# A change to a kernel

A Trainium2 kernel in raw Bass for eight cores. Each change is traced through the code before it is run; then its result is given, and at the end why.

## The inputs

From the reference program:

~~~python
kernel_name = 'mk_seq_postln_d1_jaxref_1024_c1c411'
~~~

The reference program's inputs, by name, type and shape, before any split over the cores:

~~~text
L0_attn_hidden_states: float32 [4, 4096, 1024]
L0_attn_Wq: float32 [256, 1024]
L0_attn_Wk: float32 [256, 1024]
L0_attn_Wv: float32 [1024, 1024]
L0_attn_Wo: float32 [1024, 1024]
L0_attn_gamma: float32 [16]
L0_attn_beta: float32 [16]
L0_ffn_Wp1: float32 [1024, 128]
L0_ffn_bp1: float32 [128]
L0_ffn_Wp2: float32 [128, 8]
L0_ffn_bp2: float32 [8]
L0_ffn_W1: float32 [8, 1024, 2048]
L0_ffn_b1: float32 [8, 2048]
L0_ffn_W2: float32 [8, 2048, 1024]
L0_ffn_b2: float32 [8, 1024]
L0_ffn_Wo: float32 [1024, 1024]
L0_ffn_bo: float32 [1024]
~~~

## The kernel

This version passes the check below. Parts that the changes do not touch are left out, as marked.

~~~python
import numpy as np
import concourse.bass as bass
import concourse.mybir as mybir
from concourse.bass_utils import run_bass_kernel_spmd
from contextlib import ExitStack
F32 = mybir.dt.float32
BF16 = mybir.dt.bfloat16
I32 = mybir.dt.int32
AF = mybir.ActivationFunctionType
ALU = mybir.AluOpType
AX = mybir.AxisListType
B, T, D = 4, 4096, 1024
H, FD, HD = 16, 16, 64
F = 2048
E = 8
NAV = 128
EPS_LN = 1e-5
EPS_Z = 1e-10
NO = 16
NX = 6
VW = 65
POS = [4 * ((c // 2) % 4) + 2 * (c // 8) + c % 2 for c in range(H)]
HEAD = [POS.index(p) for p in range(H)]
C_SC, C_ME, C_MO, C_M, C_OMM, C_EPS, C_EPS4 = 0, 1, 2, 3, 4, 5, 6
C_M8, C_GB, C_XL, C_WP2, C_BP1, C_BP2, C_B1, C_B2 = 8, 268, 300, 308, 316, 317, 325, 341
C_E8, C_ONE, C_N = 349, 357, 485
T_ORDER = [("kq", 0), ("qfT", 0), ("qfT", 1), ("kq", 1), ("rt", 0)]
for _i in range(NO):
    T_ORDER += [("kq", _i + 2)] if _i + 2 < NO else []
    T_ORDER += [("oT", _i)]
    T_ORDER += [("qfT", 2 * _i + 2)] if _i + 1 < NO else []
    T_ORDER += [("rt", {1: 2, 2: 4, 3: 6}[_i])] if _i in (1, 2, 3) else []
    T_ORDER += [("qfT", 2 * _i + 3)] if _i + 1 < NO else []
    T_ORDER += [("rt", {0: 1, 1: 3, 2: 5}[_i])] if _i in (0, 1, 2) else []
    T_ORDER += [("x1T", _i - 12)] if _i >= 12 else []
T_AT = {u: n for n, u in enumerate(T_ORDER)}
NT = len(T_ORDER)
def p_o(i, half):
    return half if i == 0 else 3 * i + 1 + half
def p_wo(i):
    return 3 * i + 6 if i < NO - 1 else 49
def p_out(i):
    return 50 + i
def g_h(st, ft):
    return 28 * st + ft
def g_x1T(st, tc):
    return 28 * st + 16 + tc
def g_r(st, dt):
    return 28 * st + (20 if st < 3 else 16) + dt
SEMS = ("iota setup cst wo wo2_0 wo2_1 qf_last one wkc wqc qk_ps v_ps st_ps sq var std cr v kf pre pre8 stot "
        "sfree qf8 eo eoz xlb t_ps t s_ps s p_ps p qf mask var1 std1 rstd1 x1 wp rt1 rt2 rt3 rt4 rt5 idx bias "
        "w2 g_ps g bo xb var2 std2 rstd2 y st0 st1 m0 wk0 wk1 wk2 wk3 wq0 wq1 wq2 wq3 wv0 wv1 wv2 wv3 "
        "x0 x1b x2 x3 x4 x5 xr0 xr1 xr2 w1").split()
def build_nc():
    nc = bass.Bass("TRN2", target_bir_lowering=False)
    d = {}
    for name, shape in [
        ("xo", [NO, 128, 1024]), ("xw", [NO, 128, 1024]), ("xres", [T // 2, D]), ("xl", [128, 8]),
        ("cmask", [1, 1]), ("wq", [128, 2048]), ("wk", [128, 2048]), ("wv", [128, 8192]), ("wo", [128, 8192]),
        ("gamma", [1, FD]), ("beta", [1, FD]),
        ("wp1", [128, 1024]), ("bp1", [128, 1]), ("wp2", [NAV, E]), ("bp2", [1, E]),
        ("W1", [E * 1024, F]), ("W2", [E * F, D]), ("b1", [E * 128, 16]), ("b2", [E * 128, 8]),
        ("wo2", [128, 8192]), ("bo", [1, D]),
    ]:
        d[name] = nc.dram_tensor(name, shape, F32, kind="ExternalInput").ap()
    out_h = nc.dram_tensor("out", [T // 2, D], F32, kind="ExternalOutput").ap()
    with ExitStack() as stack:
        en = stack.enter_context
        WP = en(nc.sbuf_tensor("wproj", [128, 18432], BF16))
        WO = en(nc.sbuf_tensor("wo_h", [128, 8192], BF16))
        VX = en(nc.sbuf_tensor("vx", [128, NO * 1040], BF16))
        XN = en(nc.sbuf_tensor("xn", [128, NO * 768], BF16))
        PRE = en(nc.sbuf_tensor("pre", [128, NO * 1300], BF16))
        FQ = en(nc.sbuf_tensor("feat", [128, 2 * 2176], BF16))
        QFT = en(nc.sbuf_tensor("qfT", [128, 2 * 2048], BF16))
        KQ = en(nc.sbuf_tensor("kq", [128, 2 * 896], BF16))
        ATT = en(nc.sbuf_tensor("att", [128, 2 * 2048], BF16))
        XR = en(nc.sbuf_tensor("xr", [128, 3 * 1024], F32))
        OSB = en(nc.sbuf_tensor("osb", [128, 2 * 1024], BF16))
        OT0 = en(nc.sbuf_tensor("oT", [128, 1024], BF16))
        X1T = en(nc.sbuf_tensor("x1T", [128, 4096], BF16))
        CF = en(nc.sbuf_tensor("cf", [128, C_N], F32))
        ident = en(nc.sbuf_tensor("ident", [128, 128], BF16))
        one = en(nc.sbuf_tensor("one", [128, 1], BF16))
        io = en(nc.sbuf_tensor("io", [128, 48], I32))
        tmp = en(nc.sbuf_tensor("tmp", [128, 64], F32))
        st = en(nc.sbuf_tensor("st", [128, 128], F32))
        rtf = en(nc.sbuf_tensor("rtf", [128, 256], F32))
        rtb = en(nc.sbuf_tensor("rtb", [128, 48], BF16))
        idx = en(nc.sbuf_tensor("idx", [128, 32], I32))
        p01 = en(nc.psum_tensor("p01", [128, 1024], F32))
        p23 = en(nc.psum_tensor("p23", [128, 1024], F32))
        p45 = en(nc.psum_tensor("p45", [128, 1024], F32))
        p67 = en(nc.psum_tensor("p67", [128, 1024], F32))
        s = {nm: en(nc.semaphore("s_" + nm)) for nm in SEMS}
        blk = en(nc.Block())
        wqk3 = WP[:, 0:4096].rearrange("p (k n) -> p k n", n=512)
# ... lines 98 to 100 left out
        HSB = WO
# ... lines 102 to 104 left out
        OT = [OT0[:], XN[:, 9728:10752]]
# ... lines 106 to 111 left out
        RT = XN[:, 8192:12288]
        kf = [FQ[:, 2176 * i:2176 * (i + 1)] for i in range(2)]
        XB = FQ[:, 0:4096].bitcast(F32)
        soth = QFT[:, 0:2600].bitcast(F32)
        YO = QFT[:, 0:4096].bitcast(F32)
# ... lines 117 to 120 left out
        WP1 = WP[:, 16384:18432].bitcast(F32)
        qfl8 = OSB[0:1, 0:128]
        xnl = OSB[0:1, 128:512]
        stf = X1T[:, 0:2600].bitcast(F32)
        STOT = X1T[:, 2600:3900]
        olast = OSB[0:1, 1024:2048]
        iod = X1T[:, 0:256].bitcast(I32)
        att = [ATT[:, 2048 * i:2048 * (i + 1)] for i in range(2)]
        BO = WP[:, 16384:18432].bitcast(F32)
# ... lines 130 to 143 left out
        gb = sb + tb
        xsem = [s[n] for n in ("x0", "x1b", "x2", "x3", "x4", "x5")]
        def stcol(pos):
            return p01[:, (pos // 7) * 512 + (pos % 7) * 65:][:, 0:65] if pos < 14 else sthi[:, (pos - 14) * 65:][:, 0:65]
        def window(a, off, dims):
            return bass.AP(a.tensor, a.offset + off, [[a.ap[0][0], a.ap[0][1]]] + dims)
        @blk.gpsimd
        def _(eng):
# ... lines 152 to 156 left out
            def load_x(ci):
                if ci >= NX:
                    eng.wait_ge(s["v_ps"], 2 * (ci - NX) + 2)
                src = d["xo"][ci] if ci < NO else d["xw"][ci - NO]
                eng.dma_start(xt[ci % NX], src).then_inc(xsem[ci % NX], 16)
            def own_rows(j):
                eng.wait_ge(s["pre"], j + 1)
                if j == 0:
                    eng.wait_ge(s["setup"], 1)
                eng.tensor_tensor(pre[j][:, 1040:1300], pre[j][:, 1040:1300], mask8, ALU.mult).then_inc(s["pre8"], 1)
# ... lines 167 to 179 left out
            def even_odd(i):
                x4 = xe[i % 2].rearrange("p (b a g f) -> p b a g f", a=2, g=8, f=16)
                q4 = xn[i][:, 0:256].rearrange("p (b g f) -> p b g f", g=8, f=16)
                if i >= 2:
                    eng.wait_ge(s["t_ps"], T_AT["kq", i - 2] + 1)
                if i == 0:
                    eng.wait_ge(s["kf"], 2 * NO)
                for a in range(2):
                    ins = eng.tensor_copy(x4[:, :, a, a::2, :], q4[:, :, a::2, :])
                ins.then_inc(s["eo"], 1)
            def masks(i, u0):
                for u in (u0, u0 + 1):
                    eng.wait_ge(s["s"], 4 * i + u + 1)
                    a4 = att[i % 2][:, 512 * u:512 * (u + 1)]
                    eng.affine_select(a4, a4, pattern=[[0, 4], [1, 128]], compare_op=ALU.is_ge, fill=0.0,
                                      base=0, channel_multiplier=-1).then_inc(s["mask"], 1)
            def load_w1(k):
                eng.indirect_dma_start(W1E[:, 2048 * k:2048 * (k + 1)], None, d["W1"],
                                       bass.IndirectOffsetOnAxis(ap=idx[:, k:k + 1], axis=0)).then_inc(s["w1"], 16)
            def load_w2(f):
                eng.wait_ge(s["p_ps"], p_o((2048 * (f + 1) - 1) // 2600, 1) + 1)
                eng.indirect_dma_start(W2E[:, 1024 * f:1024 * (f + 1)], None, d["W2"],
                                       bass.IndirectOffsetOnAxis(ap=idx[:, 8 + f:9 + f], axis=0)).then_inc(s["w2"], 16)
# ... lines 203 to 208 left out
            for i in range(NO):
# ... lines 210 to 222 left out
                    load_w1(2 * i - 7)
                if i in (9, 10, 11, 12):
                    for f in range(3 * (i - 9), 3 * (i - 9) + 3):
                        load_w2(f)
                if i == 13:
                    for f in range(12, 14):
                        load_w2(f)
                if i == 14:
                    for f in range(14, 16):
                        load_w2(f)
                    eng.wait_ge(s["t_ps"], T_AT["kq", 10] + 1)
                    eng.dma_start(WO2[:, 0:4096], d["wo2"][:, 0:4096]).then_inc(s["wo2_0"], 16)
                    eng.dma_start(WO2[:, 4096:8192], d["wo2"][:, 4096:8192]).then_inc(s["wo2_1"], 16)
            eng.wait_ge(s["bo"], 1)
            eng.wait_ge(s["t_ps"], T_AT["qfT", 2 * NO - 1] + 1)
            for i in range(NO):
                eng.wait_ge(s["x1"], i + 1)
                if i >= 2:
                    eng.wait_ge(s["var2"], i - 1)
                eng.tensor_tensor(XB[:, 1024 * (i % 2):1024 * (i % 2 + 1)], vx[i][:, 0:1024], BO,
                                  ALU.add).then_inc(s["xb"], 1)
        @blk.sync
        def _(eng):
            for j in range(4):
                eng.dma_start(wstage[0][:, 512 * j:512 * (j + 1)],
                              d["wk"][:, 512 * j:512 * (j + 1)]).then_inc(s["wk%d" % j], 16)
            for off, nm, n in ((C_GB, "gamma", 16), (C_GB + 16, "beta", 16), (C_M, "cmask", 1), (C_BP2, "bp2", 8)):
                eng.dma_start(CF[:, off:off + n], d[nm].broadcast_to([128, n])).then_inc(s["cst"], 16)
            for off, nm, n in ((C_XL, "xl", 8), (C_WP2, "wp2", 8), (C_BP1, "bp1", 1)):
                eng.dma_start(CF[:, off:off + n], d[nm]).then_inc(s["cst"], 16)
            for j in range(4):
                eng.dma_start(wstage[1][:, 512 * j:512 * (j + 1)],
                              d["wq"][:, 512 * j:512 * (j + 1)]).then_inc(s["wq%d" % j], 16)
            eng.wait_ge(s["v_ps"], 4 * NO)
            eng.dma_start(WP1, d["wp1"]).then_inc(s["wp"], 16)
            for i in range(NO):
                if i == 2:
                    eng.wait_ge(s["t_ps"], T_AT["rt", 0] + 1)
                if i == 6:
                    eng.wait_ge(s["t_ps"], T_AT["rt", 5] + 1)
                    eng.dma_start(BO, d["bo"].broadcast_to([128, D])).then_inc(s["m0"], 16)
                if i >= 3:
                    eng.wait_ge(s["x1"], i - 2)
                eng.dma_start(xr[i % 3], d["xres"][128 * i:128 * (i + 1), :]).then_inc(s["xr%d" % (i % 3)], 16)
            for i in range(NO):
                eng.wait_ge(s["y"], i + 1)
                eng.dma_start(out_h[128 * i:128 * (i + 1), :],
                              YO[:, 1024 * (i % 2):1024 * (i % 2 + 1)]).then_inc(s["st%d" % (i % 2)], 16)
            eng.wait_ge(s["st0"], 8 * 16)
            eng.wait_ge(s["st1"], 8 * 16)
        @blk.tensor
        def _(eng):
            def project(ci):
                x = xt[ci % NX]
                eng.wait_ge(xsem[ci % NX], 16 * (ci // NX + 1))
                if ci == 0:
                    eng.wait_ge(s["wkc"], 4)
                if ci == NO:
                    eng.wait_ge(s["wqc"], 4)
                if ci >= 2:
                    eng.wait_ge(s["cr"], ci - 1)
                c0 = 256 if ci < NO else 0
                for k in range(8):
                    ins = eng.matmul(qkb[ci % 2][:, c0:512], x[:, 128 * k:128 * (k + 1)], wqk3[:, k, c0:512],
                                     start=(k == 0), stop=(k == 7))
                ins.then_inc(s["qk_ps"], 1)
                for w in range(2):
                    n = 2 * ci + w
                    if n >= 3:
                        eng.wait_ge(s["v"], n - 2)
                    for k in range(8):
                        if n == 0 and k % 2 == 0:
                            eng.wait_ge(s["wv%d" % (k // 2)], 16)
                        ins = eng.matmul(vb[n % 3], x[:, 128 * k:128 * (k + 1)], wv3[:, k, 512 * w:512 * (w + 1)],
                                         start=(k == 0), stop=(k == 7))
                    ins.then_inc(s["v_ps"], 1)
            def state(ci):
                v = vx[ci % NO]
                f = kf[ci % 2]
                eng.wait_ge(s["kf"], ci + 1)
                eng.wait_ge(s["v"], 2 * ci + 2)
                if ci == 0:
                    eng.wait_ge(s["one"], 1)
                if ci >= NO:
                    eng.wait_ge(s["pre"], ci - NO + 1)
                for pos in range(H):
                    c = HEAD[pos]
                    eng.matmul(stcol(pos), f[:, 128 * c:128 * (c + 1)], v[:, VW * pos:VW * (pos + 1)],
                               start=(ci == 0 and pos in (0, 7, 14)), stop=False, skip_group_check=True)
# ... lines 312 to 326 left out
            state(2 * NO - 1)
            def tuse(name, i):
                n = T_AT[name, i]
                if n >= 2:
                    eng.wait_ge(s["t"], n - 1)
                return tb[n % 2]
            def kq(i):
                t = tuse("kq", i).bitcast(BF16)
                eng.wait_ge(s["qf8"], i + 1)
                eng.wait_ge(s["eo"], i + 1)
                for b in range(2):
                    eng.transpose(t[:, 128 * b:128 * (b + 1)], xn[i][:, 256 + 128 * b:384 + 128 * b], ident[:])
                for b in range(4):
                    eng.transpose(t[:, 256 + 128 * b:384 + 128 * b], xe[i % 2][:, 128 * b:128 * (b + 1)], ident[:])
                eng.transpose(t[:, 768:896], kf[i % 2][:, 2048:2176], ident[:]).then_inc(s["t_ps"], 1)
            def qfT(i, half):
                t = tuse("qfT", 2 * i + half).bitcast(BF16)
                eng.wait_ge(s["qf"], i + 1)
                for p in range(8):
                    c = HEAD[8 * half + p]
                    ins = eng.transpose(t[:, 128 * p:128 * (p + 1)], kf[i % 2][:, 128 * c:128 * (c + 1)], ident[:])
                ins.then_inc(s["t_ps"], 1)
            def scores(i, u):
                n = 4 * i + u
                if u == 0:
                    eng.wait_ge(s["t"], T_AT["kq", i] + 1)
                if n >= 2:
                    eng.wait_ge(s["s"], n - 1)
                for b in range(2):
                    ins = eng.matmul(sb[n % 2][:, 256 * b:256 * (b + 1)], kT[i % 2][32 * u:32 * (u + 1), 128 * b:128 * (b + 1)],
                                     qeo[i % 2][32 * u:32 * (u + 1), 256 * b:256 * (b + 1)], start=True, stop=True,
                                     skip_group_check=True, tile_position=(32 * u, 0))
                ins.then_inc(s["s_ps"], 1)
            def output(i, half):
                n = p_o(i, half)
                if n >= 2:
                    eng.wait_ge(s["p"], n - 1)
                else:
                    eng.wait_ge(s["sfree"], 1)
                eng.wait_ge(s["t"], T_AT["qfT", 2 * i + half] + 1)
                if half == 0:
                    eng.wait_ge(s["pre8"], i + 1)
                bank = pp[n % 2]
                for u in (2 * half, 2 * half + 1):
                    o = bank[:, 512 * (u % 2):512 * (u % 2) + 260]
                    for j in range(4):
                        pos = 4 * u + j
                        eng.matmul(o[:, 65 * j:65 * (j + 1)], QFT[:, 2048 * (i % 2) + 128 * pos:2048 * (i % 2) + 128 * (pos + 1)],
                                   pre[i][:, 65 * pos:65 * (pos + 1)], start=(j == 0), stop=False, skip_group_check=True)
                for u in (2 * half, 2 * half + 1):
                    o = bank[:, 512 * (u % 2):512 * (u % 2) + 260]
                    eng.matmul(o, qf8T[i % 2][32 * u:32 * (u + 1), :], pre[i][32 * u:32 * (u + 1), 1040:1300],
                               start=False, stop=False, skip_group_check=True, tile_position=(32 * u, 0))
                for u in (2 * half, 2 * half + 1):
                    o = bank[:, 512 * (u % 2):512 * (u % 2) + 260]
                    eng.wait_ge(s["mask"], 4 * i + u + 1)
                    for j in range(4):
                        pos = 4 * u + j
                        ins = eng.matmul(o[:, 65 * j:65 * (j + 1)], att[i % 2][:, 128 * pos - 0:128 * (pos + 1)],
                                         vx[i][:, 65 * pos:65 * (pos + 1)], start=False, stop=(j == 3), skip_group_check=True)
                ins.then_inc(s["p_ps"], 1)
            def oT(i):
                t = tuse("oT", i).bitcast(BF16)
                eng.wait_ge(s["p"], p_o(i, 1) + 1)
                for k in range(8):
                    ins = eng.transpose(t[:, 128 * k:128 * (k + 1)], OSB[:, 1024 * (i % 2) + 128 * k:1024 * (i % 2) + 128 * (k + 1)],
                                        ident[:])
                ins.then_inc(s["t_ps"], 1)
            def wo(i, w):
                n = p_wo(i)
                if w == 0:
                    eng.wait_ge(s["p"], n - 1)
                    eng.wait_ge(s["t"], T_AT["oT", i] + 1)
                for k in range(8):
                    ins = eng.matmul(pp[n % 2][:, 512 * w:512 * (w + 1)], OT[i % 2][:, 128 * k:128 * (k + 1)],
                                     WO[:, 1024 * k + 512 * w:1024 * k + 512 * (w + 1)], start=(k == 0), stop=(k == 7))
                if w == 1:
                    ins.then_inc(s["p_ps"], 1)
            def x1T(t, i):
                eng.wait_ge(s["x1"], i + 1)
                for k in range(8):
                    ins = eng.transpose(t[:, 128 * k:128 * (k + 1)], vx[i][:, 128 * k:128 * (k + 1)], ident[:])
                return ins
            def router(n):
                if n == 0:
                    t = tuse("rt", 0)
                    eng.wait_ge(s["qf_last"], 1)
                    for c in range(17):
                        src = qfl[:, 128 * c:128 * (c + 1)] if c < 16 else qfl8
                        ins = eng.matmul(t[:, c:c + 1], src, one[0:1, 0:1], start=True, stop=True)
                    ins.then_inc(s["t_ps"], 1)
                    return
                t = tuse("rt", n)
                if n == 1:
                    eng.wait_ge(s["p"], 4)
                    for k in range(8):
                        ins = eng.matmul(t[:, k:k + 1], olast[:, 128 * k:128 * (k + 1)], one[0:1, 0:1], start=True, stop=True)
                elif n == 2:
                    eng.wait_ge(s["t"], T_AT["rt", 1] + 1)
                    for m in range(8):
                        for k in range(8):
                            ins = eng.matmul(t[:, m:m + 1], WO[:, 1024 * k + 128 * m:1024 * k + 128 * (m + 1)],
                                             rtb[:, 32 + k:33 + k], start=(k == 0), stop=(k == 7))
                elif n == 3:
                    eng.wait_ge(s["rt1"], 1)
                    ins = eng.matmul(t[:, 0:1], onesf, rtf[:, 16:17], start=True, stop=True)
                elif n == 4:
                    eng.wait_ge(s["rt2"], 1)
                    ins = eng.matmul(t[:, 0:1], onesf, rtf[:, 34:35], start=True, stop=True)
                elif n == 5:
                    eng.wait_ge(s["rt3"], 1)
                    for k in range(8):
                        ins = eng.matmul(t[:, 0:1], WP1[:, 128 * k:128 * (k + 1)], rtf[:, 40 + k:41 + k],
                                         start=(k == 0), stop=(k == 7))
                else:
                    eng.wait_ge(s["t"], T_AT["rt", 5] + 1)
                    ins = eng.matmul(t[:, 0:8], rtf[:, 64:192], CF[:, C_WP2:C_WP2 + 8], start=True, stop=True)
                ins.then_inc(s["t_ps"], 1)
            def router_out(half):
                if half == 0:
                    eng.wait_ge(s["stot"], 1)
                    eng.wait_ge(s["t"], T_AT["rt", 0] + 1)
                eng.wait_ge(s["p"], half + 1)
                bank = pp[half]
                for u in (2 * half, 2 * half + 1):
                    o = bank[0:1, 512 * (u % 2):512 * (u % 2) + 260]
                    for j in range(4):
                        pos = 4 * u + j
                        c = HEAD[pos]
                        eng.matmul(o[:, 65 * j:65 * (j + 1)], rtb[:, 8 + c:9 + c], STOT[:, 65 * pos:65 * (pos + 1)],
                                   start=(j == 0), stop=False, skip_group_check=True)
                    ins = eng.matmul(o, rtb[32 * u:32 * (u + 1), 24:25], STOT[32 * u:32 * (u + 1), 1040:1300],
                                     start=False, stop=True, skip_group_check=True, tile_position=(32 * u, 0))
                ins.then_inc(s["p_ps"], 1)
            eng.wait_ge(s["v"], 4 * NO)
            eng.wait_ge(s["cr"], 2 * NO + 1)
            kq(0)
            scores(0, 0)
            scores(0, 1)
            qfT(0, 0)
            qfT(0, 1)
            scores(0, 2)
            scores(0, 3)
            kq(1)
            router(0)
            eng.wait_ge(s["wo"], 16)
            for i in range(NO):
                output(i, 0)
                output(i, 1)
                if i + 2 < NO:
                    kq(i + 2)
                if i + 1 < NO:
                    scores(i + 1, 0)
                    scores(i + 1, 1)
                if i == 0:
                    router_out(0)
                    router_out(1)
                else:
                    wo(i - 1, 0)
                oT(i)
                if i + 1 < NO:
                    qfT(i + 1, 0)
                    scores(i + 1, 2)
                    scores(i + 1, 3)
                if i in (1, 2, 3):
                    router(2 * i)
                if i > 0:
                    wo(i - 1, 1)
                if i + 1 < NO:
                    qfT(i + 1, 1)
                if i in (0, 1, 2):
                    router(2 * i + 1)
                if i >= 12:
                    x1T(tuse("x1T", i - 12).bitcast(BF16), i - 12).then_inc(s["t_ps"], 1)
            wo(NO - 1, 0)
            wo(NO - 1, 1)
            x1t3 = X1T[:].rearrange("p (k t) -> p k t", t=512)
            def guse(n):
                if n >= 4:
                    eng.wait_ge(s["g"], n - 3)
                return gb[n % 4]
            eng.wait_ge(s["t"], NT)
            eng.wait_ge(s["s"], 4 * NO)
            eng.wait_ge(s["w1"], 8 * 16)
            for sc in range(4):
                if sc > 0:
                    eng.wait_ge(s["g"], g_x1T(sc - 1, 3) + 1)
                for ft in range(16):
                    g = guse(g_h(sc, ft))
                    for k in range(8):
                        ins = eng.matmul(g, W1E[:, 2048 * k + 128 * ft:2048 * k + 128 * (ft + 1)], x1t3[:, k, :],
                                         start=(k == 0), stop=(k == 7))
                    ins.then_inc(s["g_ps"], 1)
                if sc < 3:
                    for tc in range(4):
                        g = guse(g_x1T(sc, tc))
                        x1T(g.bitcast(BF16), 4 * sc + 4 + tc).then_inc(s["g_ps"], 1)
                if sc == 0:
                    eng.wait_ge(s["w2"], 16 * 16)
                for dt in range(8):
                    g = guse(g_r(sc, dt))
                    for f in range(16):
                        if dt == 0:
                            eng.wait_ge(s["g"], g_h(sc, f) + 1)
# ... lines 531 to 533 left out
                for tc in range(4):
                    n = p_out(4 * sc + tc)
                    eng.wait_ge(s["p"], n - 1)
                    for w in range(2):
                        for k in range(8):
# ... lines 539 to 542 left out
                            ins = eng.matmul(pp[n % 2][:, 512 * w:512 * (w + 1)], RT[:, 512 * k + 128 * tc:512 * k + 128 * (tc + 1)],
                                             WO2[:, 1024 * k + 512 * w:1024 * k + 512 * (w + 1)], start=(k == 0), stop=(k == 7))
                    ins.then_inc(s["p_ps"], 1)
        @blk.scalar
        def _(eng):
            def project(ci):
# ... lines 549 to 553 left out
                for w in range(2):
# ... lines 555 to 558 left out
                    v3 = vx[ci % NO].rearrange("p (h c) -> p h c", c=VW)
                    eng.copy(v3[:, 8 * w:8 * (w + 1), 0:64],
                             vb[n % 3].rearrange("p (h c) -> p h c", c=64)).then_inc(s["v"], 1)
                eng.wait_ge(s["var"], ci + 1)
                eng.activation(tmp[:, c0 // 16:32], st[:, 32 + c0 // 16:64], AF.Sqrt, bias=CF[:, C_EPS:C_EPS + 1],
                               scale=1.0 / 16).then_inc(s["std"], 1)
            def prefix(j):
                eng.wait_ge(s["st_ps"], NO + j)
                lo = p01[:].rearrange("p (a n) -> p a n", n=512)[:, :, 0:455]
                if j == 0:
                    eng.copy(soth[:, 0:910].rearrange("p (a n) -> p a n", n=455), lo)
                    eng.copy(soth[:, 910:1300], sthi)
                    eng.drain()
                    eng.activation(lo, lo, AF.Identity, scale=CF[:, C_M:C_M + 1])
                    eng.activation(sthi, sthi, AF.Identity, scale=CF[:, C_M:C_M + 1])
                    eng.drain()
                sc = CF[:, C_SC:C_SC + 1]
                eng.activation(pre[j][:, 0:910].rearrange("p (a n) -> p a n", n=455), lo, AF.Identity, scale=sc)
                eng.activation(pre[j][:, 910:1300], sthi, AF.Identity, scale=sc).then_inc(s["pre"], 1)
            eng.wait_ge(s["setup"], 1)
            for ci in range(2 * NO):
                project(ci)
                if ci > NO:
                    prefix(ci - NO - 1)
            eng.wait_ge(s["qk_ps"], 2 * NO + 1)
            eng.activation(sqb[0:1, 0:256], qkb[0][0:1, 0:256], AF.Square).then_inc(s["sq"], 1)
            prefix(NO - 1)
            eng.wait_ge(s["var"], 2 * NO + 1)
            eng.activation(tmp[0:1, 0:16], st[0:1, 32:48], AF.Sqrt, bias=CF[0:1, C_EPS:C_EPS + 1],
                           scale=1.0 / 16).then_inc(s["std"], 1)
            def tuse(name, i):
                n = T_AT[name, i]
                eng.wait_ge(s["t_ps"], n + 1)
                return tb[n % 2]
            def kq(i):
                t = tuse("kq", i).bitcast(BF16)
                if i >= 2:
                    eng.wait_ge(s["p_ps"], p_o(i - 2, 1) + 1)
                eng.copy(KQ[:, 896 * (i % 2):896 * (i % 2 + 1)], t[:, 0:896]).then_inc(s["t"], 1)
            def qfT(i, half):
                t = tuse("qfT", 2 * i + half).bitcast(BF16)
                if i == 0:
                    eng.wait_ge(s["sfree"], 1)
                if i >= 2:
                    eng.wait_ge(s["p_ps"], p_o(i - 2, half) + 1)
                eng.copy(QFT[:, 2048 * (i % 2) + 1024 * half:2048 * (i % 2) + 1024 * (half + 1)], t).then_inc(s["t"], 1)
            def scores(i, u):
                n = 4 * i + u
                eng.wait_ge(s["s_ps"], n + 1)
                if i >= 2:
                    eng.wait_ge(s["p_ps"], p_o(i - 2, u // 2) + 1)
                eng.activation(att[i % 2][:, 512 * u:512 * (u + 1)], sb[n % 2], AF.Square, scale=0.25).then_inc(s["s"], 1)
            def oT(i):
                t = tuse("oT", i).bitcast(BF16)
                if i >= 2:
                    eng.wait_ge(s["p_ps"], p_wo(i - 2) + 1)
                eng.copy(OT[i % 2], t).then_inc(s["t"], 1)
            def x1T(t, tc):
                return eng.copy(X1T[:].rearrange("p (k t) -> p k t", t=512)[:, :, 128 * tc:128 * (tc + 1)],
                                t.rearrange("p (k t) -> p k t", t=128))
            def std1(i):
                eng.wait_ge(s["var1"], i + 1)
                o = 8 * (i % 2)
                eng.activation(st[:, o + 2:o + 3], st[:, o + 1:o + 2], AF.Sqrt, bias=CF[:, C_EPS:C_EPS + 1],
                               scale=1.0).then_inc(s["std1"], 1)
            def norm1(i):
                o = 8 * (i % 2)
                eng.wait_ge(s["rstd1"], i + 1)
                eng.activation(vx[i][:, 0:1024], xr[i % 3], AF.Identity, bias=st[:, o + 4:o + 5],
                               scale=st[:, o + 3:o + 4]).then_inc(s["x1"], 1)
            def router(n):
                t = tuse("rt", n)
                if n == 0:
                    eng.copy(rtb[:, 8:25], t[:, 0:17]).then_inc(s["t"], 1)
                elif n == 1:
                    eng.copy(rtb[:, 32:40], t[:, 0:8]).then_inc(s["t"], 1)
                elif n == 2:
                    eng.copy(rtf[:, 0:8], t[:, 0:8]).then_inc(s["t"], 1)
                elif n == 3:
                    eng.activation(rtf[:, 17:18], t[:, 0:1], AF.Copy, bias=0.0, scale=1.0 / D).then_inc(s["t"], 1)
                elif n == 4:
                    eng.activation(rtf[:, 35:36], t[:, 0:1], AF.Sqrt, bias=CF[:, C_EPS:C_EPS + 1],
                                   scale=1.0 / D).then_inc(s["t"], 1)
                elif n == 5:
                    eng.activation(rtf[:, 64:192], t[:, 0:1].broadcast_to([128, 128]), AF.Gelu,
                                   bias=CF[:, C_BP1:C_BP1 + 1]).then_inc(s["t"], 1)
                else:
                    eng.copy(rtf[:, 200:208], t[:, 0:8]).then_inc(s["t"], 1)
            kq(0)
            scores(0, 0)
            scores(0, 1)
            qfT(0, 0)
            qfT(0, 1)
            scores(0, 2)
            scores(0, 3)
            kq(1)
            router(0)
            for i in range(NO):
                if i + 2 < NO:
                    kq(i + 2)
                if i + 1 < NO:
                    scores(i + 1, 0)
                    scores(i + 1, 1)
                if i >= 3:
                    norm1(i - 3)
                oT(i)
                if i + 1 < NO:
                    qfT(i + 1, 0)
                    scores(i + 1, 2)
                    scores(i + 1, 3)
                if i >= 2:
                    std1(i - 2)
                if i in (1, 2, 3):
                    router(2 * i)
                if i + 1 < NO:
                    qfT(i + 1, 1)
                if i in (0, 1, 2):
                    router(2 * i + 1)
                if i >= 12:
                    x1T(tuse("x1T", i - 12).bitcast(BF16), i - 12).then_inc(s["t"], 1)
            norm1(NO - 3)
            def gwait(n):
                eng.wait_ge(s["g_ps"], n + 1)
                return gb[n % 4]
            eng.wait_ge(s["bias"], 32)
            for sc in range(4):
                for ft in range(16):
                    g = gwait(g_h(sc, ft))
                    if sc == 0 and ft == 0:
                        eng.wait_ge(s["p_ps"], p_wo(NO - 1) + 1)
                    eng.activation(HSB[:, 512 * ft:512 * (ft + 1)], g, AF.Gelu,
                                   bias=CF[:, C_B1 + ft:C_B1 + ft + 1]).then_inc(s["g"], 1)
                    if sc == 0 and ft == 3:
                        std1(NO - 2)
                        std1(NO - 1)
                        norm1(NO - 2)
                        norm1(NO - 1)
                if sc < 3:
                    for tc in range(4):
                        x1T(gwait(g_x1T(sc, tc)).bitcast(BF16), tc).then_inc(s["g"], 1)
                for dt in range(8):
                    g = gwait(g_r(sc, dt))
                    eng.activation(RT[:, 512 * dt:512 * (dt + 1)], g, AF.Identity,
                                   bias=CF[:, C_B2 + dt:C_B2 + dt + 1]).then_inc(s["g"], 1)
                for n in range(4 * sc - 1 if sc > 0 else 0, 4 * sc + 3 if sc < 3 else NO):
                    o = 8 * (n % 2)
                    eng.wait_ge(s["var2"], n + 1)
                    eng.activation(st[:, o + 2:o + 3], st[:, o + 1:o + 2], AF.Sqrt, bias=CF[:, C_EPS4:C_EPS4 + 1],
                                   scale=1.0).then_inc(s["std2"], 1)
                    if n >= 2:
# ... lines 709 to 713 left out
        def _(eng):
            eng.wait_ge(s["iota"], 1)
            eng.tensor_scalar(ident[:], iod, 0, None, ALU.is_equal)
            eng.memset(one[:], 1.0)
            eng.memset(onesf, 1.0)
# ... lines 719 to 740 left out
            def center(src, c0, j, done):
                w3 = src[:, 512 * j:512 * (j + 1)].rearrange("p (g f) -> p g f", f=16)
                eng.reduce_sum(st[:, 96:128].unsqueeze(2), w3, axis=AX.X)
                eng.drain()
                eng.tensor_scalar(st[:, 64:96], st[:, 96:128], 1.0 / 16, None, ALU.mult)
                eng.drain()
                eng.tensor_tensor(wqk3[:, 2 * j:2 * j + 2, c0:c0 + 256].rearrange("p k (h f) -> p k h f", f=16),
                                  w3.rearrange("p (k h) f -> p k h f", k=2),
                                  st[:, 64:96].rearrange("p (k h) -> p k h", k=2).unsqueeze(3).broadcast_to([128, 2, 16, 16]),
                                  ALU.subtract).then_inc(done, 1)
# ... lines 751 to 756 left out
            def var(ci, P, c0, c1):
                g0, g1 = c0 // 16, c1 // 16
                eng.wait_ge(s["sq"], ci + 1)
                if ci >= 1:
                    eng.wait_ge(s["std"], ci)
                eng.reduce_sum(st[0:P, 32 + g0:32 + g1].unsqueeze(2),
                               sqb[0:P, c0:c1].rearrange("p (g f) -> p g f", f=16), axis=AX.X).then_inc(s["var"], 1)
# ... lines 764 to 778 left out
            def shift(dst, P, c0, c1):
                eng.tensor_tensor(dst, cgb[0:P, c0:c1].rearrange("p (g f) -> p g f", f=16),
                                  bet[0:P].unsqueeze(1).broadcast_to([P, 16, 16]), ALU.add)
            def wrap(x):
                x3 = x.rearrange("p (g f) -> p g f", f=24)
                eng.drain()
                eng.tensor_copy(x3[:, :, 16:24], x3[:, :, 0:8])
                eng.drain()
            def small_features(dst8, x):
                for b in range(2):
                    ins = eng.tensor_tensor(window(dst8, 16 * b, [[32, 4], [8, 2], [1, 8]]),
                                            window(x, 192 * b, [[48, 4], [24, 2], [1, 8]]),
                                            window(x, 192 * b + 8, [[48, 4], [24, 2], [1, 8]]), ALU.mult)
                return ins
            def main_features(dst, x):
                return eng.tensor_tensor(dst.rearrange("p (h d i) -> p h d i", d=8, i=16),
                                         window(x, 0, [[24, 16], [0, 8], [1, 16]]),
                                         window(x, 0, [[24, 16], [1, 8], [1, 16]]), ALU.mult)
            def key_features(ci):
                k3 = kx[ci % 2].rearrange("p (g f) -> p g f", f=24)[:, :, 0:16]
                shift(k3, 128, 256, 512)
                if ci >= NO:
                    shift(xn[ci - NO][:, 0:256].rearrange("p (g f) -> p g f", f=16), 128, 0, 256)
                wrap(kx[ci % 2])
                if ci >= NO:
                    eng.tensor_copy(xn[ci - NO][:, 256:512].rearrange("p (g f) -> p g f", f=16), k3)
                if ci >= 2:
                    eng.wait_ge(s["st_ps"], ci - 1)
                small_features(kf[ci % 2][:, 2048:2176], kx[ci % 2])
                main_features(kf[ci % 2][:, 0:2048], kx[ci % 2]).then_inc(s["kf"], 1)
# ... lines 809 to 818 left out
            def query_small(i):
                if i >= 2:
                    eng.wait_ge(s["t_ps"], T_AT["kq", i - 2] + 1)
                eng.tensor_copy(qx[i % 2].rearrange("p (g f) -> p g f", f=24)[:, :, 0:16],
                                xn[i][:, 0:256].rearrange("p (g f) -> p g f", f=16))
                wrap(qx[i % 2])
                small_features(kf[i % 2][:, 2048:2176], qx[i % 2]).then_inc(s["qf8"], 1)
            def query_features(i):
                if i >= 2:
                    eng.wait_ge(s["t_ps"], T_AT["qfT", 2 * (i - 2) + 1] + 1)
                main_features(kf[i % 2][:, 0:2048], qx[i % 2]).then_inc(s["qf"], 1)
            eng.wait_ge(s["st_ps"], 2 * NO - 1)
# ... lines 831 to 853 left out
            def divide(bank, P, dst, n):
                o4 = bank[0:P].rearrange("p (a n) -> p a n", n=512)[:, :, 0:260].rearrange("p a (j c) -> p a j c", c=65)
                z4 = tmp[0:P, 0:8].rearrange("p (a j) -> p a j", j=4).unsqueeze(3)
                r4 = tmp[0:P, 8:16].rearrange("p (a j) -> p a j", j=4).unsqueeze(3)
                eng.wait_ge(s["p_ps"], n + 1)
                eng.tensor_scalar(z4, o4[:, :, :, 64:65], EPS_Z, None, ALU.add)
                eng.drain()
                eng.reciprocal(r4, z4)
                eng.drain()
                eng.tensor_tensor(dst.rearrange("p (a j c) -> p a j c", j=4, c=64), o4[:, :, :, 0:64],
                                  r4.broadcast_to([P, 2, 4, 64]), ALU.mult).then_inc(s["p"], 1)
                eng.drain()
            def residual(i):
                n = p_wo(i)
                y = xr[i % 3]
                eng.wait_ge(s["p_ps"], n + 1)
                eng.wait_ge(s["xr%d" % (i % 3)], 16 * (i // 3 + 1))
                eng.tensor_tensor(y, y, pp[n % 2][:], ALU.add).then_inc(s["p"], 1)
            def var1(i):
                o = 8 * (i % 2)
                y = xr[i % 3]
                eng.bn_stats(st[:, 16:22], y[:, 0:512])
                eng.bn_stats(st[:, 22:28], y[:, 512:1024])
                eng.drain()
                if i >= 2:
                    eng.wait_ge(s["x1"], i - 1)
                eng.bn_aggr(st[:, o:o + 2], st[:, 16:28]).then_inc(s["var1"], 1)
            def rstd1(i):
                o = 8 * (i % 2)
                eng.wait_ge(s["std1"], i + 1)
                eng.reciprocal(st[:, o + 3:o + 4], st[:, o + 2:o + 3])
                eng.drain()
                eng.scalar_tensor_tensor(st[:, o + 4:o + 5], st[:, o:o + 1], -1.0, st[:, o + 3:o + 4],
                                         ALU.mult, ALU.mult).then_inc(s["rstd1"], 1)
            def router(n):
                if n == 2:
                    eng.wait_ge(s["t"], T_AT["rt", 2] + 1)
                    eng.tensor_tensor(rtf[:, 8:16], rtf[:, 0:8], CF[:, C_XL:C_XL + 8], ALU.add)
                    eng.drain()
                    eng.reduce_sum(rtf[:, 16:17], rtf[:, 8:16], axis=AX.X).then_inc(s["rt1"], 1)
                elif n == 3:
                    eng.wait_ge(s["t"], T_AT["rt", 3] + 1)
                    eng.tensor_scalar(rtf[:, 18:26], rtf[:, 8:16], rtf[:, 17:18], None, ALU.subtract)
                    eng.drain()
                    eng.tensor_tensor(rtf[:, 26:34], rtf[:, 18:26], rtf[:, 18:26], ALU.mult)
                    eng.drain()
                    eng.reduce_sum(rtf[:, 34:35], rtf[:, 26:34], axis=AX.X).then_inc(s["rt2"], 1)
                elif n == 4:
                    eng.wait_ge(s["t"], T_AT["rt", 4] + 1)
                    eng.wait_ge(s["wp"], 16)
                    eng.reciprocal(rtf[:, 36:37], rtf[:, 35:36])
                    eng.drain()
                    eng.tensor_scalar(rtf[:, 40:48], rtf[:, 18:26], rtf[:, 36:37], None, ALU.mult).then_inc(s["rt3"], 1)
                else:
                    eng.wait_ge(s["t"], T_AT["rt", 6] + 1)
                    eng.tensor_tensor(rtf[:, 208:216], rtf[:, 200:208], CF[:, C_BP2:C_BP2 + 8], ALU.add)
                    eng.drain()
                    eng.tensor_reduce(rtf[:, 216:217], rtf[:, 208:216], axis=AX.X, op=ALU.max)
                    eng.drain()
                    eng.tensor_scalar(rtf[:, 224:232], rtf[:, 208:216], rtf[:, 216:217], None, ALU.is_ge)
                    eng.drain()
                    eng.scalar_tensor_tensor(rtf[:, 232:240], rtf[:, 224:232], -8.0, CF[:, C_E8:C_E8 + 8], ALU.mult, ALU.add)
                    eng.drain()
                    eng.tensor_reduce(rtf[:, 217:218], rtf[:, 232:240], axis=AX.X, op=ALU.min)
                    eng.drain()
                    eng.tensor_scalar(rtf[:, 218:219], rtf[:, 217:218], 1024.0, None, ALU.mult)
                    eng.tensor_scalar(rtf[:, 219:220], rtf[:, 217:218], 2048.0, None, ALU.mult)
                    eng.tensor_scalar(rtf[:, 220:221], rtf[:, 217:218], 128.0, None, ALU.mult)
                    eng.drain()
                    eng.tensor_scalar(idx[:, 0:8], io[:, 16:24], rtf[:, 218:219], None, ALU.add)
                    eng.tensor_scalar(idx[:, 8:24], io[:, 24:40], rtf[:, 219:220], None, ALU.add)
                    eng.tensor_scalar(idx[:, 24:25], io[:, 0:1], rtf[:, 220:221], None, ALU.add)
                    eng.drain().then_inc(s["idx"], 1)
            for i in range(NO):
                if i >= 2:
                    residual(i - 2)
                for half in range(2):
                    divide(pp[p_o(i, half) % 2], 128, OSB[:, 1024 * (i % 2) + 512 * half:1024 * (i % 2) + 512 * (half + 1)],
                           p_o(i, half))
                if i == 0:
                    divide(pp[0], 1, olast[:, 0:512], 2)
                    divide(pp[1], 1, olast[:, 512:1024], 3)
                if i >= 3:
                    rstd1(i - 3)
                if i + 2 < NO:
                    query_features(i + 2)
                if i == 10:
                    eng.wait_ge(s["m0"], 16)
                    eng.tensor_scalar(BO, BO, 0.15, None, ALU.mult).then_inc(s["bo"], 1)
                if i == 2:
                    router(3)
                if i >= 2:
                    var1(i - 2)
                if i in (1, 2, 3):
                    router(2 * i)
                if i + 3 < NO:
                    query_small(i + 3)
            rstd1(NO - 3)
            for i in (NO - 2, NO - 1):
                residual(i)
                eng.drain()
                var1(i)
            rstd1(NO - 2)
            rstd1(NO - 1)
            def rstd2(n):
                o = 8 * (n % 2)
                eng.wait_ge(s["std2"], n + 1)
                eng.reciprocal(st[:, o + 3:o + 4], st[:, o + 2:o + 3])
                eng.drain()
                eng.scalar_tensor_tensor(st[:, o + 4:o + 5], st[:, o:o + 1], -1.0, st[:, o + 3:o + 4],
                                         ALU.mult, ALU.mult).then_inc(s["rstd2"], 1)
            for i in range(NO):
                o = 8 * (i % 2)
                y = xr[i % 3]
                n = p_out(i)
                if i == 0:
                    eng.wait_ge(s["x1"], NO)
                elif i % 4 == 0:
                    rstd2(i - 1)
                if i >= 3:
                    eng.wait_ge(s["y"], i - 2)
                eng.wait_ge(s["p_ps"], n + 1)
                eng.wait_ge(s["xb"], i + 1)
                eng.scalar_tensor_tensor(y, pp[n % 2][:], 0.15, XB[:, 1024 * (i % 2):1024 * (i % 2 + 1)],
# ... lines 978 to 988 left out
_NC_CACHE = []
def kernel(**inputs):
    X = np.asarray(inputs["L0_attn_hidden_states"], dtype=np.float32)
# ... lines 992 to 1007 left out
    def rows(w):
        return np.ascontiguousarray(w.reshape(8, 128, -1).transpose(1, 0, 2).reshape(128, -1))
# ... lines 1010 to 1021 left out
    def chunks(x):
        return np.ascontiguousarray(x.reshape(NO, 128, 8, 128).transpose(0, 3, 2, 1).reshape(NO, 128, 1024))
# ... lines 1024 to 1045 left out
~~~

## The check

Each version is built for the chip and then run in the instruction-level simulator with its race detector on. The run must end, and the outputs must be finite and agree with the reference within bounds. A version can fail by a data race, a semaphore race, a deadlock, NaN or inf, wrong values, a read of memory that it has not written, or a refusal by the build. The simulator fills memory that was never written with NaN and refuses most reads of bytes that still belong to an earlier tile.

## Change 1, to the kernel above

~~~diff
--- before.py
+++ after.py
@@ -27,7 +27,6 @@
 T_ORDER = [("kq", 0), ("qfT", 0), ("qfT", 1), ("kq", 1), ("rt", 0)]
 for _i in range(NO):
     T_ORDER += [("kq", _i + 2)] if _i + 2 < NO else []
-    T_ORDER += [("oT", _i)]
     T_ORDER += [("qfT", 2 * _i + 2)] if _i + 1 < NO else []
     T_ORDER += [("rt", {1: 2, 2: 4, 3: 6}[_i])] if _i in (1, 2, 3) else []
     T_ORDER += [("qfT", 2 * _i + 3)] if _i + 1 < NO else []
@@ -50,7 +49,7 @@
 SEMS = ("iota setup cst wo wo2_0 wo2_1 qf_last one wkc wqc qk_ps v_ps st_ps sq var std cr v kf pre pre8 stot "
         "sfree qf8 eo eoz xlb t_ps t s_ps s p_ps p qf mask var1 std1 rstd1 x1 wp rt1 rt2 rt3 rt4 rt5 idx bias "
         "w2 g_ps g bo xb var2 std2 rstd2 y st0 st1 m0 wk0 wk1 wk2 wk3 wq0 wq1 wq2 wq3 wv0 wv1 wv2 wv3 "
-        "x0 x1b x2 x3 x4 x5 xr0 xr1 xr2 w1").split()
+        "x0 x1b x2 x3 x4 x5 xr0 xr1 xr2 w1 oT0 oT1").split()
 def build_nc():
     nc = bass.Bass("TRN2", target_bir_lowering=False)
     d = {}
@@ -264,6 +263,11 @@
                 if i >= 3:
                     eng.wait_ge(s["x1"], i - 2)
                 eng.dma_start(xr[i % 3], d["xres"][128 * i:128 * (i + 1), :]).then_inc(s["xr%d" % (i % 3)], 16)
+                eng.wait_ge(s["p"], p_o(i, 1) + 1)
+                if i >= 2:
+                    eng.wait_ge(s["p_ps"], p_wo(i - 2) + 1)
+                eng.dma_start_transpose(OT[i % 2].rearrange("p (k t) -> p k t", t=128),
+                                        OSB[:, 1024 * (i % 2):1024 * (i % 2 + 1)]).then_inc(s["oT%d" % (i % 2)], 16)
             for i in range(NO):
                 eng.wait_ge(s["y"], i + 1)
                 eng.dma_start(out_h[128 * i:128 * (i + 1), :],
@@ -385,18 +389,11 @@
                         ins = eng.matmul(o[:, 65 * j:65 * (j + 1)], att[i % 2][:, 128 * pos - 0:128 * (pos + 1)],
                                          vx[i][:, 65 * pos:65 * (pos + 1)], start=False, stop=(j == 3), skip_group_check=True)
                 ins.then_inc(s["p_ps"], 1)
-            def oT(i):
-                t = tuse("oT", i).bitcast(BF16)
-                eng.wait_ge(s["p"], p_o(i, 1) + 1)
-                for k in range(8):
-                    ins = eng.transpose(t[:, 128 * k:128 * (k + 1)], OSB[:, 1024 * (i % 2) + 128 * k:1024 * (i % 2) + 128 * (k + 1)],
-                                        ident[:])
-                ins.then_inc(s["t_ps"], 1)
             def wo(i, w):
                 n = p_wo(i)
                 if w == 0:
                     eng.wait_ge(s["p"], n - 1)
-                    eng.wait_ge(s["t"], T_AT["oT", i] + 1)
+                    eng.wait_ge(s["oT%d" % (i % 2)], 16 * (i // 2 + 1))
                 for k in range(8):
                     ins = eng.matmul(pp[n % 2][:, 512 * w:512 * (w + 1)], OT[i % 2][:, 128 * k:128 * (k + 1)],
                                      WO[:, 1024 * k + 512 * w:1024 * k + 512 * (w + 1)], start=(k == 0), stop=(k == 7))
@@ -483,7 +480,6 @@
                     router_out(1)
                 else:
                     wo(i - 1, 0)
-                oT(i)
                 if i + 1 < NO:
                     qfT(i + 1, 0)
                     scores(i + 1, 2)
@@ -608,11 +604,6 @@
                 if i >= 2:
                     eng.wait_ge(s["p_ps"], p_o(i - 2, u // 2) + 1)
                 eng.activation(att[i % 2][:, 512 * u:512 * (u + 1)], sb[n % 2], AF.Square, scale=0.25).then_inc(s["s"], 1)
-            def oT(i):
-                t = tuse("oT", i).bitcast(BF16)
-                if i >= 2:
-                    eng.wait_ge(s["p_ps"], p_wo(i - 2) + 1)
-                eng.copy(OT[i % 2], t).then_inc(s["t"], 1)
             def x1T(t, tc):
                 return eng.copy(X1T[:].rearrange("p (k t) -> p k t", t=512)[:, :, 128 * tc:128 * (tc + 1)],
                                 t.rearrange("p (k t) -> p k t", t=128))
@@ -661,7 +652,6 @@
                     scores(i + 1, 1)
                 if i >= 3:
                     norm1(i - 3)
-                oT(i)
                 if i + 1 < NO:
                     qfT(i + 1, 0)
                     scores(i + 1, 2)
@@ -927,6 +917,8 @@
             for i in range(NO):
                 if i >= 2:
                     residual(i - 2)
+                if i >= 2:
+                    eng.wait_ge(s["oT%d" % (i % 2)], 16 * (i // 2))
                 for half in range(2):
                     divide(pp[p_o(i, half) % 2], 128, OSB[:, 1024 * (i % 2) + 512 * half:1024 * (i % 2) + 512 * (half + 1)],
                            p_o(i, half))
~~~

### Trace

1. The hunks in order.
 - `T_ORDER` loses `("oT", _i)`: `T_AT`, `NT` and the `tb[n % 2]` parity shift.
 - `SEMS` gains `oT0 oT1`.
 - The sync loop gains a wait on `p`, a wait on `p_ps` for `i >= 2`, and a `dma_start_transpose` from OSB to `OT[i % 2]` with an increment of 16.
 - PE loses `oT`, and `wo` waits on `oT%d` instead of `t`. The PE call goes.
 - ScalarE loses its `oT` definition and call.
 - VectorE gains a wait on `oT%d` before the divides for `i >= 2`.

2. Do the three users of the T numbering still agree? The list starts kq0, qfT0, qfT1, kq1, rt0 at 0 to 4. Trip 0 adds kq2=5, qfT2=6, qfT3=7, rt1=8. Trip 1 adds kq3=9, qfT4=10, rt2=11, qfT5=12, rt3=13. PE issues kq(i+2), qfT(i+1,0), router(2i), qfT(i+1,1), router(2i+1), and from trip 12 x1T. ScalarE consumes in that same order. Each remaining use increments `t_ps` and `t` once, so `eng.wait_ge(s["t"], NT)` is met by the smaller NT. No `T_AT["oT", ...]` lookup remains in the printed lines.

3. Are the two banks still protected after the shift? `tuse` waits `t >= n - 1`, so use n-2 has been copied out. For kq2 (n=5, bank 1) that is t >= 4, covering index 3. For qfT2 (n=6, bank 0) it is t >= 5, covering rt0. The rule depends only on n, so changed parity does no harm. ScalarE's copy of kq(i+2) needs `p_ps` from output(i,1), issued earlier on PE; no circle forms.

4. Legality of the transpose. It is issued from sync, bf16 to bf16, SBUF to SBUF. The Trainium skill's DMA page wants HWDGE, an SBUF destination, 2-byte data, a partition count that is a multiple of 16 and 32-byte alignment. Source rows are 128; source offsets are 0 or 2048 bytes; OT[1] starts at 9728 × 2 = 19456 bytes = 608 × 32 inside XN. These fit. The destination view is [128, 8, 128] and the source is [128, 1024]. The Trainium skill does not say how `dma_start_transpose` takes a 3-D destination. Read blockwise, out[p, k, t] = in[t, 128k + p], exactly what eight PE transposes into `t[:, 128k:128(k+1)]` gave. `wo` slices `OT[i % 2][:, 128 * k:128 * (k + 1)]`, so the layout suits. The builder's own acceptance stays a residual doubt.

5. Is OSB complete before the DMA reads it? VectorE's `p` increments number the uses: 0 and 1 for i=0, 2 and 3 for olast, 4 and 5 for i=1, 6 for residual(0), 7 and 8 for i=2. The sync waits are 2, 6 and 9 for i = 0, 1, 2. In the middle, i=8: p_o(8,1)=26, wait 27. Last, i=15: p_o=47, wait 48. Each is reached only after both halves' divides, whose last write carries the increment.

6. Is OSB overwritten while the DMA reads? The added wait is `16 * (i // 2)`: i=2 wants oT0 >= 16, meaning transpose 0; i=3 wants oT1 >= 16, meaning transpose 1; i=15 wants oT1 >= 112, the seven odd transposes 1 to 13. For i=0 and i=1 there is no earlier DMA. The older users of the second half are olast: router(1) on PE reads it in trip 0, before output(1,0). divide(1) waits `p_ps` 5, later in PE order, and the skill says matmuls complete in program order. `qfl8` in the first half is read by router(0), before output(0,0) whose `p_ps` divide(0) awaits. That closes.

7. Is OT ready and free? `wo(i)` waits `16 * (i // 2 + 1)`: i=0 oT0 >= 16, i=1 oT1 >= 16, i=2 oT0 >= 32, i=15 oT1 >= 128 after eight odd transposes. Transpose i rewrites OT after `p_ps >= p_wo(i-2) + 1`: i=2 wants 7, given by wo(0,1) as the seventh PE increment (0,1 output, 2,3 router_out, 4,5 output, 6 wo). i=15 wants 46, and wo(13) is number 45. Correct.

8. Can increments of two DMAs mix on one semaphore? The skill warns that two in-flight DMAs on one semaphore can fill each other's count. Transpose i+2 is issued only after wo(i) finished, which itself waited for transpose i's full count. So at most one is outstanding on each of oT0 and oT1.

9. First tenancy of OT[1] = XN[:, 9728:10752]. The layout of neighbouring views is in left-out lines. Formerly ScalarE wrote it; now the sync queue does. Does p >= 6 carry the same history? divide(1) follows VectorE's earlier work and waits for output(1,1). That waited `t` for qfT(1,1), so earlier ScalarE work is behind it, and `mask` 8, so GpSimd's is too. At the far end RT overlaps OT[1], but ScalarE writes RT after `p_ps >= p_wo(NO - 1) + 1`, and wo(15) had awaited transpose 15.

10. Deadlock through the sync queue, now carrying waits inside the load loop. Trip 0: `p >= 2` needs only outputs 0. xr(1) then loads; residual(0) in VectorE's trip 2 needs xr0 only and p_wo(0), which needs transpose 0.
 Trip 3: sync waits x1 >= 1, from norm1(0) in ScalarE's trip 3. That needs rstd1(0), after divide(3). divide(3) needs transpose 1, already issued, and residual(1) before it needs wo(1), done in PE trip 2 with transpose 1. PE's wo(2,0) in trip 3 needs transpose 2, issued in sync trip 2. Neither needs sync trip 3.
 Trip 6: x1 >= 4 needs norm1(3) after divide(6), needing transpose 4 and residual(4), whose wo(4) also needs transpose 4. rt5 lies in trip 2, so BO loads before VectorE trip 10 wants `m0`.
 Trip 15: x1 >= 13 needs norm1(12) in ScalarE trip 15, after divide(15) with transpose 13 and residual(13); wo(14,0) in PE trip 15 needs transpose 14, from sync trip 14. The progress holds.

11. Did removing `oT` take an ordering others leaned on? output's bank reuse waits `p >= n - 1` itself; wo's too. kf reuse goes by `T_AT["qfT", ...]` and `T_AT["kq", ...]`, renumbered with the list. The BO wait by rt5 is likewise renumbered; PE order before it is unchanged.

12. Is another transposing stream alive? The skill reports silent corruption between two such streams. All printed transposing DMAs are on sync; GpSimd's printed indirect DMAs carry no transpose. PE transposes use the array.

13. Weighing: no certain fault turned up. The riskiest new access is the DMA write into OT[i % 2], closed by the wait on `p_wo(i - 2) + 1` and, for readers, by `16 * (i // 2 + 1)`. OSB reuse is closed by VectorE's new wait. What remains open is the builder's handling of a batched SBUF-to-SBUF transpose and the unseen view lines. The forecast is a pass.

Verdict before the run: it passes the check (chance of passing: 72 in 100).

### Result

The version passed the check. It also gave the right result on a Trainium2 chip.

## Why change 1 passed

A near version failed with a semaphore race:

~~~text
SemaphoreRace: SP (I-468) increments semaphore 181:s_oT from 16 to 32 and is not ordered after PE (I-2461)'s wait for it >= 16, which can be met by SP (I-465) (incremented it to 16) and also by this update: on hardware the wait may pass after either.
~~~

From that version to this one:

~~~diff
--- before.py
+++ after.py
@@ -50,5 +50,5 @@
         "sfree qf8 eo eoz xlb t_ps t s_ps s p_ps p qf mask var1 std1 rstd1 x1 wp rt1 rt2 rt3 rt4 rt5 idx bias "
         "w2 g_ps g bo xb var2 std2 rstd2 y st0 st1 m0 wk0 wk1 wk2 wk3 wq0 wq1 wq2 wq3 wv0 wv1 wv2 wv3 "
-        "x0 x1b x2 x3 x4 x5 xr0 xr1 xr2 w1 oT").split()
+        "x0 x1b x2 x3 x4 x5 xr0 xr1 xr2 w1 oT0 oT1").split()
 def build_nc():
     nc = bass.Bass("TRN2", target_bir_lowering=False)
@@ -268,5 +268,5 @@
                     eng.wait_ge(s["p_ps"], p_wo(i - 2) + 1)
                 eng.dma_start_transpose(OT[i % 2].rearrange("p (k t) -> p k t", t=128),
-                                        OSB[:, 1024 * (i % 2):1024 * (i % 2 + 1)]).then_inc(s["oT"], 16)
+                                        OSB[:, 1024 * (i % 2):1024 * (i % 2 + 1)]).then_inc(s["oT%d" % (i % 2)], 16)
             for i in range(NO):
                 eng.wait_ge(s["y"], i + 1)
@@ -394,5 +394,5 @@
                 if w == 0:
                     eng.wait_ge(s["p"], n - 1)
-                    eng.wait_ge(s["oT"], 16 * (i + 1))
+                    eng.wait_ge(s["oT%d" % (i % 2)], 16 * (i // 2 + 1))
                 for k in range(8):
                     ins = eng.matmul(pp[n % 2][:, 512 * w:512 * (w + 1)], OT[i % 2][:, 128 * k:128 * (k + 1)],
@@ -919,5 +919,5 @@
                     residual(i - 2)
                 if i >= 2:
-                    eng.wait_ge(s["oT"], 16 * (i - 1))
+                    eng.wait_ge(s["oT%d" % (i % 2)], 16 * (i // 2))
                 for half in range(2):
                     divide(pp[p_o(i, half) % 2], 128, OSB[:, 1024 * (i % 2) + 512 * half:1024 * (i % 2) + 512 * (half + 1)],
~~~

The easiest place to break was the completion count. Transposes 0 and 1 may be in flight together: transpose 1 needs only `p >= 6`, reached after divide(1), and PE issues `wo(0, 0)` after the outputs of trip 1. Nothing holds transpose 1 back until `wo(0)` has waited.

With one `s_oT`, the near version's `wo(0, 0)` waited for 16. The message says SP (I-468), the second increment of `s_oT` and so transpose 1, is not ordered after PE (I-2461)'s wait, which either it or SP (I-465), the first increment and so transpose 0, can meet. The deciding rule comes from the message and from the skill page on DMA: two DMAs in flight on one semaphore can fill each other's count, so where a wait counts only one of them, as `wo(0, 0)`'s did, each in-flight slot needs its own.

`.then_inc(s["oT%d" % (i % 2)], 16)` gives each parity its own. The next DMA on the same semaphore, transpose i+2, follows `eng.wait_ge(s["p_ps"], p_wo(i - 2) + 1)` taken at i+2, so `wo(i)` has passed its wait. It also follows `eng.wait_ge(s["p"], p_o(i, 1) + 1)` for i+2, so VectorE has passed its `16 * (i // 2)` wait. The same waits guard OT and OSB against overwrite.

The trace in hindsight. The forecast was right. Step 8 decided it: at most one transpose outstanding per semaphore, through `p_ps`. It left out VectorE's wait on the same semaphore, which is ordered before the next increment by the `p` wait counted in step 5. Step 4's layout was a reading of `dma_start_transpose`, and the result settles it: the build accepted the 3-D destination, and values were right in the simulator and on the chip. Step 9 rested on left-out view lines, and step 12 covered printed DMAs only.

To carry over. When a compute copy becomes DMAs of which two can be in flight, check, for every wait on a semaphore, that each later DMA on it is issued only after that wait has passed or after the DMAs that it counted have completed; otherwise each in-flight buffer needs its own semaphore.
